# A change to a kernel

A Trainium2 kernel in Tile for eight cores. Each change is traced through the code before it is run; then its result is given, and at the end why.

## The inputs

From the reference program:

~~~python
kernel_name = 'mk_early_fusion_d1_tok_img768_r4_2cabc1'
~~~

The reference program's inputs, by name, type and shape, before any split over the cores:

~~~text
x: bfloat16 [8, 3, 96, 96]
txt: bfloat16 [8, 512, 192]
L0_tok_W: bfloat16 [192, 768]
L0_tok_b: bfloat16 [192]
L0_attn_Wq: bfloat16 [192, 192]
L0_attn_Wk: bfloat16 [192, 192]
L0_attn_Wv: bfloat16 [192, 192]
L0_attn_Wo: bfloat16 [192, 192]
L0_attn_gammas: bfloat16 [3]
L0_attn_gn_weight: bfloat16 [192]
L0_attn_gn_bias: bfloat16 [192]
L0_ffn_router_w: bfloat16 [16, 192]
L0_ffn_w1: bfloat16 [192, 3072]
L0_ffn_w2: bfloat16 [3072, 192]
~~~

## The kernel

This version passes the check below.

~~~python
import numpy as np
import ml_dtypes
from concourse import bass, mybir
from concourse.libnrt import get_dma_mask_from_physical, logical_to_physical_core_id, PhysicalAddress
BF = mybir.dt.bfloat16
F32 = mybir.dt.float32
AF = mybir.ActivationFunctionType
OP = mybir.AluOpType
AX = mybir.AxisListType
L = 548
NB = 5
D = 192
NW = 24
NP = 36
EPS = 1e-5
CA = 384
PS = bass.MemoryType.PSUM
def input_shard_spec():
    ax = ("core_a", "core_b", "hbm")
    return {"x": (ax, None, None, None), "txt": (ax, None, None)}
def _expert(w):
    return w if w < 8 else 8 + (w - 8) // 2
def kernel(tc, ins, outs):
    nc = tc.nc
    V, S, G, T, SP = nc.vector, nc.scalar, nc.gpsimd, nc.tensor, nc.sync
    out = outs[0]
    x = ins["x"]
    with (
        tc.tile_pool(name="const", bufs=1) as cp,
        tc.tile_pool(name="sb", bufs=3) as sb,
        tc.tile_pool(name="sbT", bufs=8) as sbT,
        tc.tile_pool(name="psS", bufs=3, space=PS) as psS,
        tc.tile_pool(name="psT", bufs=2, space=PS) as psT,
        tc.tile_pool(name="psO", bufs=1, space=PS) as psO,
        tc.tile_pool(name="psY", bufs=1, space=PS) as psY,
        tc.tile_pool(name="psX", bufs=1, space=PS) as psX,
    ):
        def bank(pool, dt=F32):
            return pool.tile([128, 512 if dt == F32 else 1024], dt, name="bank")
        ntmp = [0]
        def tmp(dt=F32):
            ntmp[0] += 1
            return bank((psO, psY)[ntmp[0] % 2], dt)
        def order(inst, prev):
            tc.add_manual_dep(inst.ins, prev.ins.name,
                              mybir.DependencyInfo(mybir.DependencyClass.NoSync, mybir.DependencyReason.DATA),
                              reason="order")
        pe_prev = [None]
        def pch(inst):
            if pe_prev[0] is not None:
                order(inst, pe_prev[0])
            pe_prev[0] = inst
            return inst
        ident = cp.tile([128, 128], BF, name="ident")
        h = cp.tile([128, NB, D], BF, name="h")
        hN = cp.tile([128, 4, D], BF, name="hN")
        wqk = cp.tile([128, 3, D], BF, name="wqk")
        wst = cp.tile([96, 2, 2, D], BF, name="wst")
        wtok = cp.tile([96, 2, 768], BF, name="wtok")
        patch = cp.tile([128, 768], BF, name="patch")
        patchT = cp.tile([128, 6, 128], BF, name="patchT")
        bb = cp.tile([NP, D], BF, name="bb")
        gam = cp.tile([128, 3], BF, name="gam")
        gnp = cp.tile([96, 2, 2], BF, name="gnp")
        rw = cp.tile([16, D], BF, name="rw")
        w1 = cp.tile([128, 2, 3072], BF, name="w1")
        w2 = cp.tile([128, NW, D], BF, name="w2")
        dist = cp.tile([128, L], F32, name="dist")
        dec = cp.tile([128, 3, L], F32, name="dec")
        sel = cp.tile([96, 2, 2, 96], BF, name="sel")
        vmask = cp.tile([128, 4, 128], BF, name="vmask")
        vone = cp.tile([128, 3 * 65], F32, name="vone")
        hd = lambda t: (96 * t + np.arange(96)) // 64
        sel_np = np.zeros((96, 2, 2, 96), np.float32)
        for t in range(2):
            for u in range(2):
                sel_np[:, t, u, :] = hd(t)[:, None] == hd(u)[None, :]
        vm_np = np.zeros((128, 4, 128), np.float32)
        for b in range(4):
            for i in range(5):
                if b < i:
                    vm_np[:, b, 36 + i] = 1.0
        vo_np = np.zeros((128, 3, 65), np.float32)
        vo_np[0:36, :, 64] = 1.0
        sel_d = nc.inline_tensor(sel_np.reshape(96, -1).astype(ml_dtypes.bfloat16), name="sel_c")
        vm_d = nc.inline_tensor(vm_np.reshape(128, -1).astype(ml_dtypes.bfloat16), name="vm_c")
        vo_d = nc.inline_tensor(vo_np.reshape(128, -1), name="vo_c")
        def wload(eng, k, name):
            eng.dma_start(out=wst[:, k, :, :], in_=ins[name][:, :].rearrange("(z p) d -> p z d", p=96))
        def xload(eng, i, c):
            eng.dma_start(out=patch[6 * i:6 * i + 6, 256 * c:256 * c + 256].rearrange("j (r q) -> j r q", r=16),
                          in_=x[0, c, 16 * i:16 * i + 16, :].rearrange("r (j q) -> j r q", q=16))
        S.preload_act_table_set("natural_log_exp_and_others")
        SP.dma_start(out=h[:, 0:4, :], in_=ins["txt"][0, :, :].rearrange("(p s) d -> p s d", s=4))
        SP.dma_start(out=wqk[:, 0, :], in_=ins["L0_attn_Wq"][0:128, :])
        SP.dma_start(out=wqk[:, 1, :], in_=ins["L0_attn_Wk"][0:128, :])
        SP.dma_start(out=wqk[0:64, 2, :], in_=ins["L0_attn_Wq"][128:192, :])
        SP.dma_start(out=wqk[64:128, 2, :], in_=ins["L0_attn_Wk"][128:192, :])
        wload(SP, 0, "L0_attn_Wv")
        S.dma_start(out=wtok[:], in_=ins["L0_tok_W"][:, :].rearrange("(z p) d -> p z d", p=96))
        G.memset(ident[:], 1.0)
        G.affine_select(out=ident[:], in_=ident[:], pattern=[[-1, 128]], compare_op=OP.is_equal,
                        fill=0.0, base=0, channel_multiplier=1)
        G.dma_start(out=gam[:], in_=ins["L0_attn_gammas"][:].partition_broadcast(128))
        G.iota(dist[:], pattern=[[1, L]], base=0, channel_multiplier=-1, allow_small_or_imprecise_dtypes=True)
        V.memset(patch[:], 0.0)
        V.memset(h[:, 4, :], 0.0)
        for n, (i, c) in enumerate([(i, c) for i in range(6) for c in range(3)]):
            xload(G if n % 5 in (1, 3) else SP, i, c)
        SP.dma_start(out=vmask[:].rearrange("p b c -> p (b c)"), in_=vm_d[:, :])
        SP.dma_start(out=bb[:], in_=ins["L0_tok_b"][:].partition_broadcast(NP))
        SP.dma_start(out=vone[:], in_=vo_d[:, :])
        wload(SP, 1, "L0_attn_Wo")
        SP.dma_start(out=hN[:, 0:2, :], in_=ins["txt"][0, 0:256, :].rearrange("(p s) d -> p s d", s=2))
        SP.dma_start(out=hN[:, 2:4, :], in_=ins["txt"][0, 256:512, :].rearrange("(s p) d -> p s d", p=128))
        SP.dma_start(out=rw[:], in_=ins["L0_ffn_router_w"][:, :])
        SP.dma_start(out=gnp[:, 0, :], in_=ins["L0_attn_gn_weight"][:].rearrange("(t p) -> p t", p=96))
        SP.dma_start(out=gnp[:, 1, :], in_=ins["L0_attn_gn_bias"][:].rearrange("(t p) -> p t", p=96))
        SP.dma_start(out=sel[:].rearrange("p a b c -> p (a b c)"), in_=sel_d[:, :])
        SP.dma_start(out=w1[:, 0, :], in_=ins["L0_ffn_w1"][0:128, :])
        SP.dma_start(out=w1[:, 1, :], in_=ins["L0_ffn_w1"][64:192, :])
        SP.dma_start(out=w2[:, 0:8, :], in_=ins["L0_ffn_w2"][0:1024, :].rearrange("(b p) d -> p b d", p=128))
        SP.dma_start(out=w2[:, 8:24, :].rearrange("p (b s) d -> p b s d", s=2),
                     in_=ins["L0_ffn_w2"][1024:3072, :].rearrange("(b p s) d -> p b s d", p=128, s=2))
        wT = cp.tile([96, 2, 576], BF, name="wT")
        woT = cp.tile([96, 2, D], BF, name="woT")
        rwT = cp.tile([128, 2, 16], BF, name="rwT")
        wtokT = cp.tile([128, 6, D], BF, name="wtokT")
        xn = cp.tile([128, NB, D], BF, name="xn")
        xnT = cp.tile([96, 2, 640], BF, name="xnT")
        qp = [cp.tile([128, 640], BF, name=f"qp{k}") for k in range(3)]
        kA = cp.tile([128, L], BF, name="kA")
        kB = cp.tile([128, L], BF, name="kB")
        va = cp.tile([128, NB, 3, 65], BF, name="va")
        wvp = cp.tile([96, 2, 3, 65], BF, name="wvp")
        lng = cp.tile([128, 3], F32, name="lng")
        epsb = cp.tile([128, 1], F32, name="epsb")
        onesm = cp.tile([128, 2], BF, name="onesm")
        oT = cp.tile([97, 2, 640], BF, name="oT")
        V.memset(epsb[:], EPS)
        V.memset(qp[0][64:128, :], 0.0)
        V.memset(qp[1][0:64, :], 0.0)
        V.memset(qp[2][0:64, :], 0.0)
        V.memset(qp[0][0:64, L:640], 0.0)
        V.memset(qp[1][64:128, L:640], 0.0)
        V.memset(qp[2][64:128, L:640], 0.0)
        V.memset(xnT[:, :, L:640], 0.0)
        G.memset(va[:, 0:4, :, 64:65], 1.0)
        G.memset(patchT[:], 0.0)
        G.memset(wvp[:, :, :, 64:65], 0.0)
        G.memset(rwT[0:64, 1, :], 0.0)
        G.memset(onesm[:], 1.0)
        G.memset(onesm[:, 1:2], 0.0)
        G.memset(onesm[0:NP, 1:2], 1.0)
        wd = [L - 128 * i for i in range(NB)]
        sd = [cp.tile([128, 3, wd[i] + 5], F32, name=f"sd{i}") for i in range(NB)]
        pw = [128 * (4 - i) + 128 for i in range(NB)]
        P = [cp.tile([128, 3, pw[i]], BF, name=f"P{i}") for i in range(NB)]
        for i in (3, 2, 1, 0, 4):
            G.memset(sd[i][:, :, wd[i]:wd[i] + 5], -1e30)
            if i:
                G.memset(sd[i][:, :, wd[i] + i:wd[i] + i + 1], 0.0)
            G.memset(P[i][:, :, wd[i] + 5:pw[i]], 0.0)
        st = cp.tile([128, NB, 6], F32, name="st")
        mv = cp.tile([128, NB, 2], F32, name="mv")
        rs = cp.tile([128, NB], F32, name="rs")
        def ln_stats(src, blocks, st, mv, rs):
            for b in blocks:
                V.bn_stats(out=st[:, b, :], in_=src(b))
                V.bn_aggr(out=mv[:, b, :], in_=st[:, b, :])
            b0, b1 = blocks[0], blocks[-1] + 1
            S.activation(out=rs[:, b0:b1], in_=mv[:, b0:b1, 1], func=AF.Ln, bias=epsb[:, 0:1])
            return S.activation(out=rs[:, b0:b1], in_=rs[:, b0:b1], func=AF.Exp, scale=-0.5)
        def ln_apply(eng, src, dst, b, mv, rs):
            return eng.tensor_scalar(out=dst[:, b, :], in0=src(b), scalar1=mv[:, b, 0:1], scalar2=rs[:, b:b + 1],
                              op0=OP.subtract, op1=OP.mult)
        hb = lambda b: h[:, b, :]
        rexp = ln_stats(hb, [0, 1, 2, 3], st, mv, rs)
        for t in range(2):
            pt = bank(psS, BF)
            for k in range(3):
                T.transpose(out=pt[0:96, 128 * k:128 * k + 128], in_=wqk[:, k, 96 * t:96 * t + 96], identity=ident[:])
            S.copy(out=wT[:, t, 0:384], in_=pt[0:96, 0:384])
        pt = tmp(BF)
        for t in range(2):
            for z in range(2):
                T.transpose(out=pt[0:96, 192 * t + 96 * z:192 * t + 96 * z + 96], in_=wst[:, 0, z, 96 * t:96 * t + 96],
                            identity=ident[0:96, 0:96])
        wvev = S.copy(out=wT[:, :, 384:576], in_=pt[0:96, 0:384].rearrange("d (t c) -> d t c", t=2))
        for b in range(4):
            lapply = ln_apply(V, hb, xn, b, mv, rs)
        for t in range(2):
            pt = bank(psT, BF)
            for b in range(4):
                xtr = T.transpose(out=pt[0:96, 128 * b:128 * b + 128], in_=xn[:, b, 96 * t:96 * t + 96], identity=ident[:])
            last_x = (V.tensor_copy if t else S.copy)(out=xnT[:, t, NP:L].rearrange("d (p s) -> d s p", s=4),
                                                      in_=pt[0:96, 0:512].rearrange("d (s p) -> d s p", s=4))
            if t == 0:
                xev = last_x
        for z in range(2):
            pt = tmp(BF)
            for k in range(3):
                for t in range(2):
                    order(T.transpose(out=pt[:, 192 * k + 96 * t:192 * k + 96 * t + 96],
                                      in_=wtok[:, t, 128 * (3 * z + k):128 * (3 * z + k) + 128],
                                      identity=ident[0:96, 0:96]), xtr)
            order(V.tensor_copy(out=wtokT[:, 3 * z:3 * z + 3, :], in_=pt[:, 0:576].rearrange("p (k d) -> p k d", k=3)), last_x)
        order(V.tensor_scalar(out=lng[:], in0=gam[:], scalar1=1e-18, scalar2=None, op0=OP.max), lapply)
        order(S.activation(out=lng[:], in_=lng[:], func=AF.Ln), wvev)
        for hh in range(3):
            order(S.activation(out=dec[:, hh, :], in_=dist[:], func=AF.Exp, scale=lng[:, hh:hh + 1]), xev)
        G.affine_select(out=dec[:, :, 0:128], in_=dec[:, :, 0:128], pattern=[[0, 3], [1, 128]], compare_op=OP.is_ge,
                        fill=0.0, base=0, channel_multiplier=-1)
        def qk(c0, c1):
            n = c1 - c0
            for g in range(3):
                pq = bank(psS) if n > 64 else tmp()
                for t in range(2):
                    T.matmul(out=pq[:, 0:n], lhsT=wT[:, t, 128 * g:128 * g + 128], rhs=xnT[:, t, c0:c1], start=t == 0, stop=t == 1)
                if g == 0:
                    V.tensor_scalar(out=qp[0][0:64, c0:c1], in0=pq[0:64, 0:n], scalar1=0.125, scalar2=None, op0=OP.mult)
                    V.tensor_scalar(out=qp[1][64:128, c0:c1], in0=pq[64:128, 0:n], scalar1=0.125, scalar2=None, op0=OP.mult)
                elif g == 1:
                    S.copy(out=kA[:, c0:c1], in_=pq[:, 0:n])
                else:
                    S.copy(out=kB[:, c0:c1], in_=pq[:, 0:n])
                    S.mul(out=qp[2][64:128, c0:c1], in_=pq[0:64, 0:n], mul=0.125)
        def vblk(b):
            pv = tmp()
            for t in range(2):
                T.matmul(out=pv[:, 0:D], lhsT=xnT[:, t, 128 * b:128 * b + 128], rhs=wT[:, t, 384:576], start=t == 0, stop=t == 1)
            (V.tensor_copy if b % 2 else S.copy)(out=va[:, b, :, 0:64], in_=pv[:, 0:D].rearrange("p (h e) -> p h e", h=3))
        qk(NP, L)
        for b in (3, 2, 1):
            vblk(b)
        for t in range(2):
            G.tensor_copy(out=wvp[:, t, :, 0:64], in_=wT[:, t, 384:576].rearrange("p (h e) -> p h e", h=3))
        G.memset(oT[96:97, 1, :], 1.0)
        px = bank(psX)
        pt = bank(psT, BF)
        for k in range(6):
            T.transpose(out=pt[:, 128 * k:128 * k + 128], in_=patch[:, 128 * k:128 * k + 128], identity=ident[:])
        V.tensor_copy(out=patchT[:, :, 0:NP], in_=pt[:, 0:768].rearrange("p (k c) -> p k c", k=6)[:, :, 0:NP])
        pe = tmp()
        for k in range(6):
            T.matmul(out=pe[:, 0:D], lhsT=patchT[:, k, :], rhs=wtokT[:, k, :], start=k == 0, stop=k == 5)
        V.tensor_tensor(out=h[0:NP, 4, :], in0=pe[0:NP, 0:D], in1=bb[:], op=OP.add)
        ln_stats(hb, [4], st, mv, rs)
        ln_apply(V, hb, xn, 4, mv, rs)
        pt = tmp(BF)
        for t in range(2):
            T.transpose(out=pt[0:96, 128 * t:128 * t + 128], in_=xn[:, 4, 96 * t:96 * t + 96], identity=ident[:])
        S.copy(out=xnT[:, :, 0:NP], in_=pt[0:96, 0:256].rearrange("d (t c) -> d t c", t=2)[:, :, 0:NP])
        vblk(0)
        pv = tmp()
        for b in range(4):
            T.matmul(out=pv[:, 0:195], lhsT=vmask[:, b, :], rhs=va[:, b, :, :].rearrange("p h e -> p (h e)"),
                     start=b == 0, stop=False)
        for t in range(2):
            T.matmul(out=pv[:, 0:195], lhsT=xnT[:, t, 512:640], rhs=wvp[:, t, :, :].rearrange("p h e -> p (h e)"),
                     start=False, stop=t == 1)
        V.tensor_tensor(out=va[:, 4, :, :].rearrange("p h e -> p (h e)"), in0=pv[:, 0:195], in1=vone[:], op=OP.add)
        qk(0, NP)
        pt = tmp(BF)
        for t in range(2):
            for z in range(2):
                T.transpose(out=pt[0:96, 192 * t + 96 * z:192 * t + 96 * z + 96],
                            in_=wst[:, 1, z, 96 * t:96 * t + 96], identity=ident[0:96, 0:96])
        S.copy(out=woT[:], in_=pt[0:96, 0:384].rearrange("d (t c) -> d t c", t=2))
        woP = cp.tile([96, 2, D], BF, name="woP")
        G.tensor_tensor(out=woP[:], in0=woT[:], in1=gnp[:, 0, :].unsqueeze(2).broadcast_to([96, 2, D]), op=OP.mult)
        pt = tmp(BF)
        for t in range(2):
            T.transpose(out=pt[:, 16 * t:16 * t + 16], in_=rw[:, 64 * t:64 * t + 128], identity=ident[0:16, 0:16])
        S.copy(out=rwT[:, 0, :], in_=pt[:, 0:16])
        S.copy(out=rwT[64:128, 1, :], in_=pt[64:128, 16:32])
        units = [(i, hh) for i in (3, 2, 1, 0, 4) for hh in range(3)]
        nms, pTs, pos = {}, {}, {}
        def stage_a(i, hh):
            w = wd[i]
            c0 = 128 * i
            if hh == 0:
                nms[i] = cp.tile([128, 4], F32, name=f"nm{i}")
            nm = nms[i]
            kk = kB if hh == 2 else kA
            parts = [(0, w)] if w <= 512 else [(0, 274), (274, w)]
            init = 0.0 if i else -3.0e38
            for z, (a0, a1) in enumerate(parts):
                sp_ = bank(psS)
                T.matmul(out=sp_[:, 0:a1 - a0], lhsT=qp[hh][:, c0:c0 + 128], rhs=kk[:, c0 + a0:c0 + a1], start=True, stop=True)
                k = hh if z == len(parts) - 1 else 3
                V.tensor_tensor_reduce(out=sd[i][:, hh, a0:a1], in0=sp_[:, 0:a1 - a0], in1=dec[:, hh, a0:a1], scale=1.0,
                                       scalar=init, op0=OP.mult, op1=OP.max, accum_out=nm[:, k:k + 1])
                init = nm[:, 3:4]
            V.tensor_scalar(out=nm[:, hh:hh + 1], in0=nm[:, hh:hh + 1], scalar1=-1.0, scalar2=None, op0=OP.mult)
            S.activation(out=P[i][:, hh, 0:w + 5], in_=sd[i][:, hh, :], func=AF.Exp, bias=nm[:, hh:hh + 1])
        def stage_b(i, hh):
            nj = NB - i
            pt = bank(psT, BF)
            for j in range(nj):
                T.transpose(out=pt[:, 128 * j:128 * j + 128], in_=P[i][:, hh, 128 * j:128 * j + 128], identity=ident[:])
            pT = sbT.tile([128, 640], BF, name="pT")
            (V.tensor_copy if hh == 1 else S.copy)(out=pT[:, 0:128 * nj], in_=pt[:, 0:128 * nj])
            pTs[i, hh] = pT
        def stage_c(i, hh):
            nj = NB - i
            if hh == 0:
                pos[i] = bank(psO)[:, 0:195].rearrange("p (h e) -> p h e", h=3)
            pov, pT = pos[i], pTs[i, hh]
            last = i == units[-1][0]
            ch = pch if last and hh == 2 else (lambda inst: inst)
            for j in range(nj):
                ch(T.matmul(out=pov[:, hh, :], lhsT=pT[:, 128 * j:128 * j + 128], rhs=va[:, i + j, hh, :], start=j == 0, stop=j == nj - 1))
            if hh < 2:
                return
            if last:
                warm(WARM[0])
            c0 = 128 * i
            rc = sb.tile([128, 3], F32, name="rc")
            V.reciprocal(out=rc[:], in_=pov[:, :, 64])
            ob = sb.tile([128, D], BF, name="ob")
            V.tensor_tensor(out=ob[:].rearrange("p (h e) -> p h e", h=3), in0=pov[:, :, 0:64],
                            in1=rc[:].unsqueeze(2).broadcast_to([128, 3, 64]), op=OP.mult)
            oq = sb.tile([128, D], BF, name="oq")
            (V if last else G).tensor_tensor(out=oq[:], in0=ob[:], in1=ob[:], op=OP.mult)
            mc = 1 if i == 4 else 0
            def sums(k, src):
                for t in range(2):
                    ch(T.matmul(out=px[0:96, 2 * t + k:2 * t + k + 1], lhsT=src[:, 96 * t:96 * t + 96], rhs=onesm[:, mc:mc + 1],
                                start=(i, k, t) == (units[0][0], 0, 0), stop=last, skip_group_check=True))
            def flip():
                ot = bank(psY, BF)[0:96, 0:256]
                for t in range(2):
                    ch(T.transpose(out=ot[:, 128 * t:128 * t + 128], in_=ob[:, 96 * t:96 * t + 96], identity=ident[:]))
                S.copy(out=oT[0:96, :, c0:c0 + 128], in_=ot.rearrange("d (t c) -> d t c", t=2))
            if last:
                sums(0, ob)
                sums(1, oq)
                flip()
            else:
                flip()
                sums(0, ob)
                sums(1, oq)
        WARM = (8, 4, 15, 24)
        wb = [None]
        def warm(n):
            if wb[0] is None:
                wb[0] = bank(psS)
            for _ in range(n):
                pch(T.matmul(out=wb[0][:, 0:128], lhsT=ident[:], rhs=ident[:], start=True, stop=True))
        LOOK = 6
        for u in units[:LOOK]:
            stage_a(*u)
        for n, u in enumerate(units):
            if n + LOOK < len(units):
                stage_a(*units[n + LOOK])
            stage_b(*u)
            if n:
                stage_c(*units[n - 1])
        stage_c(*units[-1])
        xn2 = cp.tile([128, NB, D], BF, name="xn2")
        xn2T = cp.tile([128, 2, 512], BF, name="xn2T")
        xn2P = cp.tile([128, 2, 128], BF, name="xn2P")
        h2p = cp.tile([NP, D], F32, name="h2p")
        gsum = cp.tile([96, 2, 2], BF, name="gsum")
        m2 = cp.tile([96, 2], F32, name="m2")
        ga = cp.tile([96, 2], F32, name="ga")
        gv = cp.tile([96, 2], F32, name="gv")
        gc = cp.tile([96, 2], BF, name="gc")
        woS = cp.tile([97, 2, D], BF, name="woS")
        st2 = cp.tile([128, NB, 6], F32, name="st2")
        mv2 = cp.tile([128, NB, 2], F32, name="mv2")
        rs2 = cp.tile([128, NB], F32, name="rs2")
        nmr = cp.tile([128, NB], F32, name="nmr")
        fT = cp.tile([128, 2, 128], BF, name="fT")
        G.memset(xn2[:, 4, :], 0.0)
        G.memset(fT[:], 0.0)
        G.memset(xn2P[:, :, NP:128], 0.0)
        acb = [bank(psT) for _ in range(2)]
        acc = [acb[b % 2][:, 256 * (b // 2):256 * (b // 2) + D] for b in range(4)]
        acc4 = px[:, 64:64 + D]
        for b in range(4):
            T.matmul(out=acc[b], lhsT=ident[:], rhs=hN[:, b, :], start=b < 2, stop=False, skip_group_check=True)
        RN = 1.0 / (64.0 * L)
        V.tensor_scalar(out=gsum[:].rearrange("p t k -> p (t k)"), in0=px[0:96, 0:4], scalar1=RN, scalar2=None, op0=OP.mult)
        pr = bank(psO)[:, 0:D]
        for t in range(2):
            pch(T.matmul(out=pr, lhsT=gnp[:, 1, t:t + 1].broadcast_to([96, 128]), rhs=woT[:, t, :], start=t == 0, stop=False,
                         skip_group_check=True))
        warm(WARM[1])
        pgv = px[0:96, 32:36].rearrange("p (u k) -> p u k", u=2)
        for u in range(2):
            for t in range(2):
                pch(T.matmul(out=pgv[:, u, :], lhsT=sel[:, t, u, :], rhs=gsum[:, t, :], start=t == 0, stop=t == 1))
        pch(T.matmul(out=acc4, lhsT=ident[:], rhs=h[:, 4, :], start=True, stop=False, skip_group_check=True))
        warm(WARM[2])
        S.activation(out=m2[:], in_=pgv[:, :, 0], func=AF.Square)
        for u in range(2):
            V.scalar_tensor_tensor(out=gv[:, u:u + 1], in0=pgv[:, u, 1:2], scalar=m2[:, u:u + 1], in1=m2[:, u:u + 1],
                                   op0=OP.max, op1=OP.subtract)
        S.activation(out=gv[:], in_=gv[:], func=AF.Ln, bias=epsb[0:96, 0:1])
        S.activation(out=gv[:], in_=gv[:], func=AF.Exp, scale=-0.5)
        igc = V.scalar_tensor_tensor(out=gc[:], in0=pgv[:, :, 0], scalar=-1.0, in1=gv[:], op0=OP.mult, op1=OP.mult)
        order(V.tensor_scalar(out=woS[0:96, 0, :], in0=woP[:, 0, :], scalar1=gv[:, 0:1], scalar2=None, op0=OP.mult), igc)
        S.mul(out=woS[0:96, 1, :], in_=woP[:, 1, :], mul=gv[:, 1:2])
        for t in range(2):
            pch(T.matmul(out=pr, lhsT=gc[:, t:t + 1].broadcast_to([96, 128]), rhs=woP[:, t, :], start=False, stop=t == 1,
                         skip_group_check=True))
        S.copy(out=woS[96:97, 1, :], in_=pr[96:97, :])
        for t in range(2):
            for b in range(4):
                ot = oT[0:96 + t, t, NP:L]
                ot = ot[:, 0:256].rearrange("d (p s) -> d s p", s=2)[:, b, :] if b < 2 else ot[:, 128 * b:128 * b + 128]
                pch(T.matmul(out=acc[b], lhsT=ot,
                             rhs=woS[0:96 + t, t, :], start=False, stop=t == 1, skip_group_check=True))
        for t in range(2):
            pch(T.matmul(out=acc4, lhsT=oT[0:96 + t, t, 0:128], rhs=woS[0:96 + t, t, :], start=False, stop=t == 1,
                         skip_group_check=True))
        warm(WARM[3])
        def rstd(b0, b1, n=128):
            S.activation(out=rs2[0:n, b0:b1], in_=mv2[0:n, b0:b1, 1], func=AF.Ln, bias=epsb[0:n, 0:1])
            return S.activation(out=rs2[0:n, b0:b1], in_=rs2[0:n, b0:b1], func=AF.Exp, scale=-0.5)
        rexp = []
        for p in range(2):
            for b in (2 * p, 2 * p + 1):
                order(V.bn_stats(out=st2[:, b, :], in_=acc[b]), igc)
            for b in (2 * p, 2 * p + 1):
                agg = V.bn_aggr(out=mv2[:, b, :], in_=st2[:, b, :])
            rexp.append(rstd(2 * p, 2 * p + 2))
        for p in range(2):
            b = 2 * p + 1
            i = V.scalar_tensor_tensor(out=nmr[:, b:b + 1], in0=mv2[:, b, 0:1], scalar=-1.0, in1=rs2[:, b:b + 1], op0=OP.mult, op1=OP.mult)
            order(i, agg)
            i = V.tensor_scalar(out=xn2[:, b - 1, :], in0=acc[b - 1], scalar1=mv2[:, b - 1, 0:1], scalar2=rs2[:, b - 1:b],
                                op0=OP.subtract, op1=OP.mult)
            if p == 0:
                order(V.bn_stats(out=st2[0:NP, 4, :], in_=acc4[0:NP, :]), i)
                V.bn_aggr(out=mv2[0:NP, 4, :], in_=st2[0:NP, 4, :])
            i = S.activation(out=xn2[:, b, :], in_=acc[b], func=AF.Identity, bias=nmr[:, b:b + 1], scale=rs2[:, b:b + 1])
            order(i, rexp[1])
        ex4 = rstd(4, 5, NP)
        for b in range(4):
            pt = bank(psS, BF)
            for t in range(2):
                pch(T.transpose(out=pt[:, 128 * t:128 * t + 128], in_=xn2[:, b, 64 * t:64 * t + 128], identity=ident[:]))
            xev = (S.copy if b == 2 else V.tensor_copy)(out=xn2T[:, :, 128 * b:128 * b + 128],
                                                       in_=pt[:, 0:256].rearrange("d (t c) -> d t c", t=2))
        cscrB = nc.dram_tensor("cscrB", [16, NP], BF)
        cscrA = nc.dram_tensor("cscrA", [8, 512], BF)
        combA = cp.tile([128, 16, 512], BF, name="combA")
        combB = cp.tile([128, 16, NP], BF, name="combB")
        def router(lhs, nb, early, lg, pc):
            lg = lg.rearrange("p (b e) -> p b e", b=nb)
            for k in range(nb):
                for t in range(2):
                    pch(T.matmul(out=lg[:, k, :], lhsT=lhs(t, k), rhs=rwT[:, t, :], start=t == 0, stop=t == 1,
                                 skip_group_check=True))
            yield
            m8 = cp.tile([128, nb, 8], F32, name=f"m8{nb}")
            th = cp.tile([128, nb, 16], F32, name=f"th{nb}")
            dn = cp.tile([128, nb, 16], F32, name=f"dn{nb}")
            mr = cp.tile([128, nb, 16], F32, name=f"mr{nb}")
            cb = cp.tile([128, 192], BF, name=f"cb{nb}")
            sm = cp.tile([128, nb], F32, name=f"sm{nb}")
            G.memset(cb[:], 0.0)
            for k in range(nb):
                V.max(out=m8[:, k, :], in_=lg[:, k, :])
            V.tensor_tensor(out=th[:], in0=lg, in1=m8[:, :, 0:1].broadcast_to([128, nb, 16]), op=OP.subtract)
            ex = S.activation(out=th[:], in_=th[:], func=AF.Tanh, scale=0.5)
            order(ex, gtab())
            for k in range(nb):
                V.match_replace(out=mr[:, k, :], in_to_replace=m8[:, k, :], in_values=lg[:, k, :], imm_value=-3.0e38)
            V.tensor_tensor(out=mr[:], in0=mr[:], in1=lg, op=OP.is_lt)
            V.tensor_scalar(out=dn[:], in0=th[:], scalar1=-1.0, scalar2=1.0, op0=OP.mult, op1=OP.add)
            V.reciprocal(out=dn[:], in_=dn[:])
            V.scalar_tensor_tensor(out=mr[:], in0=th[:], scalar=1.0, in1=mr[:], op0=OP.add, op1=OP.mult)
            th = dn
            for k in range(nb):
                V.tensor_tensor_reduce(out=mr[:, k, :], in0=mr[:, k, :], in1=th[:, k, :], scale=1.0, scalar=0.0,
                                       op0=OP.mult, op1=OP.add, accum_out=sm[:, k:k + 1])
            V.reciprocal(out=sm[:], in_=sm[:])
            icb = V.tensor_tensor(out=cb[:, 0:16 * nb].rearrange("p (b e) -> p b e", b=nb), in0=mr[:],
                            in1=sm[:].unsqueeze(2).broadcast_to([128, nb, 16]), op=OP.mult)
            yield ex
            if early:
                pc = bank(psO, BF)
                for k in range(nb):
                    pch(T.transpose(out=pc[:, 128 * k:128 * k + 128], in_=cb[:, 16 * k:16 * k + 128], identity=ident[:]))
                n = 128 * nb
            else:
                n = NP
                pch(T.matmul(out=pc, lhsT=cb[:, 0:128], rhs=ident[:, 0:n], start=True, stop=True, skip_group_check=True))
            cT = cp.tile([16, n], BF, name=f"cT{nb}")
            yield cT, V.tensor_copy(out=cT[:], in_=pc[0:16, 0:n])
        gt = []
        def gtab():
            if not gt:
                gt.append(S.preload_act_table_set("gelu_apprx_tanh_and_others"))
                order(gt[0], ex4)
            return gt[0]
        lgb = bank(psO)
        rA = router(lambda t, k: xn2T[:, t, 128 * k:128 * k + 128], 4, True,
                    lgb[:, 0:64], None)
        next(rA)
        lnp = V.tensor_scalar(out=xn2[0:NP, 4, :], in0=acc4[0:NP, :], scalar1=mv2[0:NP, 4, 0:1], scalar2=rs2[0:NP, 4:5],
                              op0=OP.subtract, op1=OP.mult)
        osb = cp.tile([128, NB, D], BF, name="osb")
        hT = [cp.tile([128, 512], BF, name=f"hT{w}") for w in range(NW)]
        hP = [cp.tile([128, 12, NP], BF, name=f"hP{k}") for k in range(2)]
        seq6 = [{'S': psS, 'Y': psY, 'X': psX, 'O': psO}[c] for c in 'SSSYSSOSYSSOSYSSOSYSXSOS']
        nph = [0]
        def w1c(w, t):
            if w < 8:
                return lambda r0, r1: w1[r0:r1, t, 128 * w:128 * w + 128]
            e, s = (w - 8) // 2, (w - 8) % 2
            return lambda r0, r1: w1[r0:r1, t, 1024 + 256 * e:1280 + 256 * e].rearrange("p (q s) -> p q s", s=2)[:, :, s]
        def wide(w, out, rhs, start):
            t = w % 2
            pch(T.matmul(out=out, lhsT=w1c(w, t)(0, 128), rhs=rhs[:, t, :], start=start, stop=False, skip_group_check=True))
        def half(w, out, rhs):
            t = 1 - w % 2
            r0 = 64 * t
            pch(T.matmul(out=out, lhsT=w1c(w, t)(r0, r0 + 64), rhs=rhs[r0:r0 + 64, t, :], start=False, stop=True,
                         skip_group_check=True))
        ORD = list(range(8, NW)) + list(range(8))
        def up(g, after=None, mid=None, at=4):
            ws = ORD[4 * g:4 * g + 4]
            ph = {}
            for z, w in enumerate(ws):
                ph[w] = bank(seq6[nph[0] % len(seq6)])
                nph[0] += 1
                wide(w, ph[w][:], xn2T, True)
                if mid is not None and z == at - 1:
                    mid()
            for w in ws:
                half(w, ph[w][:], xn2T)
            for w in ws:
                gi = gl[g] = S.activation(out=hT[w][:], in_=ph[w][:], func=AF.Gelu_apprx_tanh)
                order(gi, gtab())
                if after is not None:
                    order(gi, after)
        glast = {}
        gl = {}
        def gate(g, after=None):
            for z, w in enumerate(ORD[4 * g:4 * g + 4]):
                eng = G if z == 3 and g < 5 else V
                i = eng.tensor_tensor(out=hT[w][:], in0=hT[w][:], in1=combA[:, _expert(w), :], op=OP.mult)
                if eng in glast:
                    order(i, glast[eng])
                glast[eng] = i
                if after is not None and eng is V:
                    order(i, after)
        def down(zs, blocks):
            for z in zs:
                w = ORD[z]
                for b in blocks:
                    pch(T.matmul(out=acc[b], lhsT=hT[w][:, 128 * b:128 * b + 128], rhs=w2[:, w, :],
                                 start=False, stop=z == NW - 1, skip_group_check=True))
        exA = next(rA)
        up(0, exA)
        cc = []
        up(1, mid=lambda: cc.append(next(rA)), at=2)
        cTA, _ = cc[0]
        order(lnp, _)
        order(V.tensor_copy(out=h2p[:], in_=acc4[0:NP, :]), lnp)
        for k in range(8, 16):
            if k == 11:
                SP.dma_start(out=cscrA[:, :], in_=cTA[0:8, :])
            SP.dma_start(out=combA[:, k, :], in_=cTA[k:k + 1, :].unsqueeze(1).broadcast_to([1, 128, 512]))
        for k in (0, 4):
            SP.dma_start(out=combA[:, k:k + 4, :].rearrange("p e c -> p (e c)"),
                         in_=cscrA[k:k + 4, :].rearrange("r c -> (r c)").partition_broadcast(128))
        ptp = px[:, 384:384 + 2 * NP].rearrange("p (u c) -> p u c", u=2)
        def patch_t():
            for t in range(2):
                pch(T.matmul(out=ptp[:, t, :], lhsT=xn2[:, 4, 64 * t:64 * t + 128], rhs=ident[:, 0:NP], start=True, stop=True,
                             skip_group_check=True))
        patch_t()
        V.tensor_copy(out=xn2P[:, :, 0:NP], in_=ptp)
        rP = router(lambda t, k: xn2P[:, t, :], 1, False, px[:, 256:272], px[:, 320:320 + NP])
        up(2)
        next(rP)
        order(next(rP), gl[1])
        gate(0)
        gate(1)
        down(range(0, 4), (0, 1))
        cT = []
        up(3, mid=lambda: cT.append(next(rP)[0]))
        SP.dma_start(out=cscrB[:, :], in_=cT[0][:])
        SP.dma_start(out=combB[:].rearrange("p e c -> p (e c)"), in_=cscrB[:, :].rearrange("e c -> (e c)").partition_broadcast(128))
        gate(2)
        down(range(4, 8), (0, 1))
        up(4)
        gate(3)
        down(range(8, 12), (0, 1))
        up(5)
        gate(4)
        gate(5)
        down(range(12, NW), (0, 1))
        V.tensor_copy(out=osb[:, 0, :], in_=acc[0])
        S.copy(out=osb[:, 1, :], in_=acc[1])
        php = [bank(psY), bank(psS)]
        for w in range(NW):
            wide(w, php[w % 2][:, NP * (w // 2):NP * (w // 2) + NP], xn2P[:, :, 0:NP], w < 2)
        for w in range(NW):
            half(w, php[w % 2][:, NP * (w // 2):NP * (w // 2) + NP], xn2P[:, :, 0:NP])
        for k in range(2):
            S.activation(out=hP[k][:].rearrange("p w c -> p (w c)"), in_=php[k][:, 0:12 * NP], func=AF.Gelu_apprx_tanh)
            V.tensor_tensor(out=hP[k][:, 0:4, :], in0=hP[k][:, 0:4, :],
                            in1=combB[:, 0:8, :].rearrange("p (e k) c -> p e k c", k=2)[:, :, k, :], op=OP.mult)
            V.tensor_tensor(out=hP[k][:, 4:12, :], in0=hP[k][:, 4:12, :], in1=combB[:, 8:16, :], op=OP.mult)
        pf = bank(psX)
        def down_patch(ws):
            for w in ws:
                for c in range(2):
                    pch(T.matmul(out=pf[:, NP * c:NP * c + NP], lhsT=w2[:, w, 64 * c:64 * c + 128], rhs=hP[w % 2][:, w // 2, :],
                                 start=w == 0 and c == 0, stop=w == NW - 1, skip_group_check=True))
        down(range(NW), (2,))
        S.copy(out=osb[:, 2, :], in_=acc[2])
        down(range(NW), (3,))
        V.tensor_copy(out=osb[:, 3, :], in_=acc[3])
        down_patch(range(NW))
        S.copy(out=fT[:, :, 0:NP], in_=pf[:, 0:2 * NP].rearrange("p (c k) -> p c k", c=2))
        po = bank(psS)
        for c in range(2):
            pch(T.matmul(out=po[:, 128 * c:128 * c + 128 - 64 * c], lhsT=fT[:, c, :], rhs=ident[:, 64 * c:128], start=c == 0, stop=True,
                         skip_group_check=True))
        V.tensor_tensor(out=osb[0:NP, 4, :], in0=po[0:NP, 0:D], in1=h2p[:], op=OP.add)
        pieces = [(0, 2), (2, 3), (3, 4), (4, 5)]
        rows = [NP if b0 == 4 else 128 * (b1 - b0) for b0, b1 in pieces]
        ev = [cp.tile([128, 8, 2 * D], BF, name="ev0"), cp.tile([128, 8, D], BF, name="ev2"),
              nc.dram_tensor("ev3", [8, 128, D], BF), nc.dram_tensor("ev4", [8, NP, D], BF)]
        every = [e[:] for e in ev[0:2]] + [e[:, :, :] for e in ev[2:4]]
        with tc.collective(replica_groups=[list(range(8))], shared_outs=every, sems=len(pieces)) as cc:
            for arm in tc.SwitchCoreId([mybir.EngineType.Pool, mybir.EngineType.SP], n=128):
                rank = arm.logical % 8
                phys = [logical_to_physical_core_id(arm.logical - rank + r, arm.node_id_4) for r in range(8)]
                if rank:
                    pa = PhysicalAddress.from_phys(phys[0], node_id=arm.node_id_4)
                    mask = get_dma_mask_from_physical(phys[rank], phys[0])
                    for k, (b0, b1) in enumerate(pieces):
                        n = NP if b0 == 4 else 128
                        dst = ev[k][:, rank, :] if k < 2 else ev[k][rank, :, :]
                        cc.remote_dma(dst, osb[0:n, b0:b1, :].rearrange("p b d -> p (b d)"),
                                      remote_sem=cc.sems[k], pid=pa.pnc, routing_id=pa.rid, dma_engine_mask=mask)
                else:
                    cc.wait_entry_barrier(synchronizes=every)
                    tot = sum(bin(get_dma_mask_from_physical(phys[r], phys[0])).count("1") for r in range(1, 8))
                    for k, (b0, b1) in enumerate(pieces):
                        n = NP if b0 == 4 else 128
                        t0 = 0 if b0 == 4 else NP + 128 * b0
                        t1 = t0 + rows[k]
                        q = 4 if b0 == 4 else 16
                        SP.dma_start(out=out[0, t0:t1, :].rearrange("(p b) d -> p b d", p=n), in_=osb[0:n, b0:b1, :])
                        cc.wait_inc(cc.sems[k], tot, acquire=[every[k]])
                        if k < 2:
                            SP.dma_start(out=out[1:8, t0:t1, :].rearrange("r (p s) d -> p r (s d)", p=128), in_=ev[k][:, 1:8, :])
                        else:
                            SP.dma_start(out=out[1:8, t0:t1, :].rearrange("r (q t) d -> r q (t d)", q=q),
                                         in_=ev[k][1:8, :, :].rearrange("r (q t) d -> r q (t d)", q=q))
~~~

## The check

Each version is built for the chip and then run in the instruction-level simulator with its race detector on. The run must end, and the outputs must be finite and agree with the reference within bounds. A version can fail by a data race, a semaphore race, a deadlock, NaN or inf, wrong values, a read of memory that it has not written, or a refusal by the build. The simulator fills memory that was never written with NaN and refuses most reads of bytes that still belong to an earlier tile. Tile gives a tile its slot at its first write; tiles of one tag take their slots in the order in which the code first writes them, while other ready work may be reordered; a deadlock over slots is found when the kernel is built. The race detector takes semaphore waits and drains, with what follows from them, as order. Queue order serves between TensorE's matmuls and transposes, except in the row-tile case below; on another engine it does not order a compute instruction's write after an earlier compute instruction's read, whatever the distance. It also counts as data races, when nothing orders them, two engines on one PSUM bank and 32-partition quadrant, reads included; two matmuls from different row tiles of one tiling mode into one bank and quadrant; and two Pool instructions in which different Q7 cores both read or both write the same 16 partitions, the cores being counted from each operand's start partition. A wait on an engine's compute instruction covers its earlier compute instructions. Most reads of SBUF or PSUM bytes last written under another tensor's name are refused, padding included.

## Change 1, to the kernel above

~~~diff
--- before.py
+++ after.py
@@ -470,8 +470,8 @@
             order(ex, gtab())
             for k in range(nb):
                 V.match_replace(out=mr[:, k, :], in_to_replace=m8[:, k, :], in_values=lg[:, k, :], imm_value=-3.0e38)
-            V.tensor_tensor(out=mr[:], in0=mr[:], in1=lg, op=OP.is_lt)
-            V.tensor_scalar(out=dn[:], in0=th[:], scalar1=-1.0, scalar2=1.0, op0=OP.mult, op1=OP.add)
+            lt = V.tensor_tensor(out=mr[:], in0=mr[:], in1=lg, op=OP.is_lt)
+            order(V.tensor_scalar(out=dn[:], in0=th[:], scalar1=-1.0, scalar2=1.0, op0=OP.mult, op1=OP.add), lt)
             V.reciprocal(out=dn[:], in_=dn[:])
             V.scalar_tensor_tensor(out=mr[:], in0=th[:], scalar=1.0, in1=mr[:], op0=OP.add, op1=OP.mult)
             th = dn
@@ -483,7 +483,6 @@
                             in1=sm[:].unsqueeze(2).broadcast_to([128, nb, 16]), op=OP.mult)
             yield ex
             if early:
-                pc = bank(psO, BF)
                 for k in range(nb):
                     pch(T.transpose(out=pc[:, 128 * k:128 * k + 128], in_=cb[:, 16 * k:16 * k + 128], identity=ident[:]))
                 n = 128 * nb
@@ -500,14 +499,14 @@
             return gt[0]
         lgb = bank(psO)
         rA = router(lambda t, k: xn2T[:, t, 128 * k:128 * k + 128], 4, True,
-                    lgb[:, 0:64], None)
+                    lgb[:, 0:64], px[:, 256:512].bitcast(BF))
         next(rA)
         lnp = V.tensor_scalar(out=xn2[0:NP, 4, :], in0=acc4[0:NP, :], scalar1=mv2[0:NP, 4, 0:1], scalar2=rs2[0:NP, 4:5],
                               op0=OP.subtract, op1=OP.mult)
         osb = cp.tile([128, NB, D], BF, name="osb")
         hT = [cp.tile([128, 512], BF, name=f"hT{w}") for w in range(NW)]
         hP = [cp.tile([128, 12, NP], BF, name=f"hP{k}") for k in range(2)]
-        seq6 = [{'S': psS, 'Y': psY, 'X': psX, 'O': psO}[c] for c in 'SSSYSSOSYSSOSYSSOSYSXSOS']
+        seq6 = [{'S': psS, 'Y': psY, 'X': psX, 'O': psO}[c] for c in 'SSSYOSSSYOSSSYOSSSYOSSSO']
         nph = [0]
         def w1c(w, t):
             if w < 8:
@@ -523,7 +522,7 @@
             pch(T.matmul(out=out, lhsT=w1c(w, t)(r0, r0 + 64), rhs=rhs[r0:r0 + 64, t, :], start=False, stop=True,
                          skip_group_check=True))
         ORD = list(range(8, NW)) + list(range(8))
-        def up(g, after=None, mid=None, at=4):
+        def up(g, after=None, mid=None, at=4, defer=False):
             ws = ORD[4 * g:4 * g + 4]
             ph = {}
             for z, w in enumerate(ws):
@@ -534,13 +533,19 @@
                     mid()
             for w in ws:
                 half(w, ph[w][:], xn2T)
-            for w in ws:
-                gi = gl[g] = S.activation(out=hT[w][:], in_=ph[w][:], func=AF.Gelu_apprx_tanh)
-                order(gi, gtab())
+            gs = [(w, ph[w]) for w in ws]
+            if not defer:
+                gelus(gs, after)
+            return gs
+        def gelus(gs, after=None):
+            for w, p in gs:
+                gi = S.activation(out=hT[w][:], in_=p[:], func=AF.Gelu_apprx_tanh)
+                order(gi, glp[0] if glp else gtab())
+                glp[:] = [gi]
                 if after is not None:
                     order(gi, after)
+        glp = []
         glast = {}
-        gl = {}
         def gate(g, after=None):
             for z, w in enumerate(ORD[4 * g:4 * g + 4]):
                 eng = G if z == 3 and g < 5 else V
@@ -559,7 +564,7 @@
         exA = next(rA)
         up(0, exA)
         cc = []
-        up(1, mid=lambda: cc.append(next(rA)), at=2)
+        up(1, mid=lambda: cc.append(next(rA)), at=3)
         cTA, _ = cc[0]
         order(lnp, _)
         order(V.tensor_copy(out=h2p[:], in_=acc4[0:NP, :]), lnp)
@@ -578,14 +583,18 @@
         patch_t()
         V.tensor_copy(out=xn2P[:, :, 0:NP], in_=ptp)
         rP = router(lambda t, k: xn2P[:, t, :], 1, False, px[:, 256:272], px[:, 320:320 + NP])
-        up(2)
+        gs = up(2, defer=True)
+        gelus(gs[0:2])
         next(rP)
-        order(next(rP), gl[1])
+        exP = next(rP)
+        order(exP, glp[0])
+        gelus(gs[2:4], exP)
         gate(0)
         gate(1)
+        cT = []
+        up(3)
         down(range(0, 4), (0, 1))
-        cT = []
-        up(3, mid=lambda: cT.append(next(rP)[0]))
+        cT.append(next(rP)[0])
         SP.dma_start(out=cscrB[:, :], in_=cT[0][:])
         SP.dma_start(out=combB[:].rearrange("p e c -> p (e c)"), in_=cscrB[:, :].rearrange("e c -> (e c)").partition_broadcast(128))
         gate(2)
~~~

### Trace

1. Hunks in order.
 - Router: the `is_lt` result is kept as `lt`, and the `dn` tensor_scalar is ordered behind it (both VectorE, SBUF outputs `mr` and `dn`).
 - Router, early branch: `pc = bank(psO, BF)` goes; `pc` is now the caller's argument.
 - Call of rA: the last argument becomes `px[:, 256:512].bitcast(BF)`, in px's one bank (psX, tag `bank`).
 - `seq6`: a new 24-letter pool order without X.
 - `up`: `defer`, a returned list, and a new `gelus` that chains the GELUs through `glp`; `gl` goes.
 - `up(1)`: `at=2` becomes `at=3`.
 - Patch section: `up(2)` deferred, its GELUs split 2+2 around exP, `up(3)` before `down(range(0, 4), ...)`, and the third `next(rP)` after that.

2. `lt` and `dn`. `order(V.tensor_scalar(out=dn...), lt)` runs from an earlier to a later instruction on the same queue. `dn` reads `th` after the Tanh, a tracked dependency. `lt` needs `mr` from match_replace and `lg`; neither needs `dn`. No cycle, no new bytes.

3. Shape of the new `pc`. `px[:, 256:512]` is 256 fp32 columns, or 512 bf16 columns. The transposes write `pc[:, 128*k:128*k+128]` for k=0..3, so bf16 columns 0..511, bytes 1024..2047 of the bank. Unit step and even length keep each 4-byte pair whole. The copy reads `pc[0:16, 0:n]` with n=512. Bounds and dtype are right.

4. Do the transposes spoil live px data? Live there is `acc4 = px[:, 64:64 + D]`, fp32 columns 64..255, disjoint from 256..511. The Trainium skill's PSUM page says a 2-byte transpose clears the bank's written bits, not its data. The acc4 group ended with `stop=t == 1` earlier in the pch chain, so no later accumulation needs those bits. Values survive.

5. Who else uses the px bank around that time, and in which order? In code order:
 - `bn_stats(... in_=acc4[0:NP, :])` on VectorE;
 - `next(rA)`: logits into `lgb`, in psO;
 - `lnp = V.tensor_scalar(out=xn2[0:NP, 4, :], in0=acc4[0:NP, :], ...)`: VectorE reads the px bank, partitions 0..35;
 - `exA = next(rA)` and `up(0, exA)`;
 - `up(1, mid=lambda: cc.append(next(rA)), at=3)`: inside, TensorE transposes into the px bank, then `V.tensor_copy(out=cT[:], in_=pc[0:16, 0:n])`;
 - `cTA, _ = cc[0]` and `order(lnp, _)`: lnp is put behind that copy.

6. Question: is there a path from lnp to the copy? The transposes are TensorE writes to px, and lnp is an earlier-traced VectorE read of px, in the same bank and the same quadrants 0 and 1. Columns differ, but Tile tracks same-tensor accesses of two engines by bank and serialises such a pair. The view comes from px by slice and bitcast, so it belongs to px's tile. The transposes therefore get an edge to wait for lnp.

7. The edges together:
 - the copy waits for the transposes (it reads their output);
 - the transposes wait for lnp (same bank of px, lnp traced first);
 - lnp waits for the copy (`order(lnp, _)`).
 This is a closed loop. None of the three can be scheduled first. The edge made by `order` is NoSync, but it still holds lnp out of the schedule until the copy has been placed.

8. Did the loop exist before the change? `pc = bank(psO, BF)` was a separate tile in another bank. The transposes had no edge to lnp, and `order(lnp, _)` only delayed lnp. The unchanged `order(lnp, _)` line is closed into a cycle by moving `pc` into px.

9. Could the loop open some other way? Were dependencies kept per byte, lnp (columns 64..255) and the transposes (256..511) would be independent, and lnp would follow the copy. But the bank tracking is what keeps TensorE and VectorE off one bank, since the skill's PSUM page makes a collision depend on bank and quadrant, not on address. Reordering cannot help either: lnp is traced before `up(1)`, so the direction of the bank edge is fixed.

10. New `seq6`. The string `SSSYOSSSYOSSSYOSSSYOSSSO` has 24 letters. Index 4 (first of `up(1)`) is O and takes the slot of `lgb`; the last reader of lgb is `is_lt`, traced in `exA = next(rA)`, so it can be released. Index 9 in psO waits for the GELU of index 4. Each group takes at most three psS banks against `bufs=3`. No slot loop shows here.

11. `pf = bank(psX)`. With X gone from `seq6`, pf is the second tile of psX and waits for px's last users, the rP cT copy and h2p. All are traced before it.

12. `at=3` puts three wide matmuls (indices 4, 5, 6) ahead of the transposes in the pch chain. They need slots from lgb and from `up(0)`'s GELUs, which wait on exA. None of these waits for the transposes.

13. Deferred GELUs. `gelus(gs[0:2])` sets `glp[0]`; exP goes behind it; `gelus(gs[2:4], exP)` follows. exP needs the rP logits, which need xn2P and lnp, but not `up(3)`. Index 15 in psS reuses the bank of index 10, whose GELU waits for exP: forward only. `glp` is assigned before the first call of `up`, and no use of `gl` remains.

14. `up(3)` before `down(range(0, 4), (0, 1))`, with the third `next(rP)` afterwards: the down matmuls need the gates, hence combA, hence cTA. They do not need rP's cT. combB is loaded afterwards and read only in the patch part. This order is free of loops.

15. Weighing: the only fault found is the loop of steps 6 to 8. It lies in the dependency graph itself, so it is met on every schedule and before any value could be wrong. The forecast is that instructions will wait on each other for ever, most likely found while building: transposes into px behind lnp, lnp behind the cT copy, the copy behind the transposes.

Verdict before the run: it deadlocks (chance of passing: 8 in 100).

### Result

The version deadlocked.

~~~text
concourse.bass_interp.DeadlockException: Deadlock detected!
Core 0, ins I-854, InstTensorScalarPtr from kernel.py::504 deadlocked waiting for instruction I-937, InstTensorCopy from kernel.py::493 to start in instruction I-854
Core 0, ins I-932, InstMatmult from kernel.py::487 deadlocked waiting for instruction I-854, InstTensorScalarPtr from kernel.py::504 to complete in instruction I-932
Core 0, ins I-933, InstMatmult from kernel.py::487 deadlocked waiting for instruction I-854, InstTensorScalarPtr from kernel.py::504 to complete in instruction I-933
Core 0, ins I-933, InstMatmult from kernel.py::487 deadlocked waiting for instruction I-932, InstMatmult from kernel.py::487 to start in instruction I-933
Core 0, ins I-934, InstMatmult from kernel.py::487 deadlocked waiting for instruction I-932, InstMatmult from kernel.py::487 to start in instruction I-934
Core 0, ins I-935, InstMatmult from kernel.py::487 deadlocked waiting for instruction I-932, InstMat
~~~

## Trying a fix

Steps 6 to 8 found it. I-854, at 504, is `lnp`, held for the cT copy I-937, at 493; I-932 and I-933, transposes at 487, await `lnp`. The printed message is cut. `lnp` must be traced after the transposes, keeping both its late place and px.

~~~diff
--- before.py
+++ after.py
@@ -502,6 +502,4 @@
                     lgb[:, 0:64], px[:, 256:512].bitcast(BF))
         next(rA)
-        lnp = V.tensor_scalar(out=xn2[0:NP, 4, :], in0=acc4[0:NP, :], scalar1=mv2[0:NP, 4, 0:1], scalar2=rs2[0:NP, 4:5],
-                              op0=OP.subtract, op1=OP.mult)
         osb = cp.tile([128, NB, D], BF, name="osb")
         hT = [cp.tile([128, 512], BF, name=f"hT{w}") for w in range(NW)]
@@ -567,4 +565,6 @@
         up(1, mid=lambda: cc.append(next(rA)), at=3)
         cTA, _ = cc[0]
+        lnp = V.tensor_scalar(out=xn2[0:NP, 4, :], in0=acc4[0:NP, :], scalar1=mv2[0:NP, 4, 0:1], scalar2=rs2[0:NP, 4:5],
+                              op0=OP.subtract, op1=OP.mult)
         order(lnp, _)
         order(V.tensor_copy(out=h2p[:], in_=acc4[0:NP, :]), lnp)
~~~

Traced after `up(1)`, `lnp` waits for the transposes and follows the cT copy, so every edge runs forward. The transposes fill columns 256 to 511, and `acc4` keeps its data in 64 to 255 although the bank's written bits are cleared. `h2p` and `patch_t` still follow. No bytes are added. The remaining risk is a fault in the new pool order or the split GELUs, which the first deadlock could have hidden; by the code their waits go forward. Chance of passing: 85 in 100.

The patched version passed the check.

The run confirms that the re-traced `lnp` clears the loop and that nothing hidden behind it fails the check; the patched version was not run on a chip. The patch cures the fault. `order(lnp, _)` already put `lnp` behind the copy, so no overlap that it allowed is lost, and the new `pc`, `seq6`, `at=3` and split GELUs stay. None of those was tested alone. By the code, dropping `order(lnp, _)` would also open the loop, but without the late place of `lnp`; this was not run.

## Why change 1 failed

The deciding rule is bank-level tracking plus trace order: inside one PSUM tile, two engines' accesses to a bank depend on each other in the order traced, whatever their columns. A manual edge against that order closes a loop. The hazard behind the rule is the collision by bank and quadrant of the Trainium skill's PSUM page. Before the change, `pc = bank(psO, BF)` gave the transposes another bank, so `order(lnp, _)` only delayed `lnp`.

On a chip. The build stops while the instructions are being ordered, so no program exists and nothing reaches a chip.

The trace in hindsight. The forecast was right. Steps 6 and 7 decided it, and both hold. Recounted: 256 fp32 columns are 512 bf16 columns at bytes 1024 to 2047; index 4 of the new `seq6` is O, no group takes more than three S banks, and index 15 is the third psS tile after index 10. The result settles the doubt of step 9: column distance did not free the transposes. Steps 10 to 14 found no loop in `seq6`, `at=3` or the deferred GELUs; the patched version keeps all of these, and its run agrees. The trace named no second fault, and none showed.

To carry over. When a write is moved into a PSUM bank that another tensor slice already uses, list the earlier-traced accesses, reads and writes, of that tile's bank on other engines, and check whether a manual ordering edge makes one of them wait for the moved write or for something downstream of it.
